# A change to a kernel

A Trainium2 kernel in raw Bass. Each change is traced through the code before it is run; then its result is given, and at the end why.

## The inputs

From the reference program:

~~~python
kernel_name = 'mk_early_fusion_embed_d2_tok_img1024_r4_03e2ab'
~~~

The reference program's inputs, by name, type and shape:

~~~text
x: float32 [16, 256, 256, 1]
x_txt: int32 [16, 32]
L0_tok_Wa: float32 [1024, 1]
L0_tok_ba: float32 [1]
L0_tok_Wd1: float32 [3072, 3]
L0_tok_bd1: float32 [3]
L0_tok_Wd2: float32 [12288, 3]
L0_tok_bd2: float32 [3]
L0_tok_Wd3: float32 [49152, 3]
L0_tok_bd3: float32 [3]
L0_txt_weight: float32 [50257, 256]
L0_txt_lora_A: float32 [50257, 8]
L0_txt_lora_B: float32 [8, 256]
L0_attn_Wq: float32 [256, 1024]
L0_attn_bq: float32 [1024]
L0_attn_Wk: float32 [256, 1024]
L0_attn_bk: float32 [1024]
L0_attn_Wv: float32 [256, 1024]
L0_attn_bv: float32 [1024]
L0_attn_Wo: float32 [1024, 256]
L0_attn_bo: float32 [256]
L0_ffn_g1: float32 [256]
L0_ffn_Wq: float32 [256, 256]
L0_ffn_Wdkv: float32 [256, 128]
L0_ffn_Wuk: float32 [128, 256]
L0_ffn_Wuv: float32 [128, 256]
L0_ffn_Wo: float32 [256, 256]
L0_ffn_g2: float32 [256]
L0_ffn_gate_w: float32 [256, 8]
L0_ffn_w1: float32 [8, 256, 512]
L0_ffn_w2: float32 [8, 512, 256]
L1_attn_U: float32 [256, 32]
L1_ffn_gate_w: float32 [256, 16]
L1_ffn_gate_b: float32 [16]
L1_ffn_ew1: float32 [16, 256, 512]
L1_ffn_ew3: float32 [16, 256, 512]
L1_ffn_ew2: float32 [16, 512, 256]
L1_ffn_sw1: float32 [2, 256, 512]
L1_ffn_sw3: float32 [2, 256, 512]
L1_ffn_sw2: float32 [2, 512, 256]
~~~

## The kernel

This version passes the check below. Parts that the changes do not touch are left out, as marked.

~~~python
from contextlib import ExitStack
import concourse.bass as bass
import numpy as np
from concourse import mybir
ALU = mybir.AluOpType
ACT = mybir.ActivationFunctionType
AX = mybir.AxisListType
F32 = mybir.dt.float32
F32R = mybir.dt.float32r
BF16 = mybir.dt.bfloat16
I32 = mybir.dt.int32
B, IMG, TXT, D = 16, 256, 32, 256
S = IMG + TXT
TR = 96
NJ = S // TR
NT = B * NJ
NTOK = B * S
KD = D // 128
LN_EPS, RMS_EPS = 1e-5, 1e-6
BANK = 512
NEG = -1e30
class Tally:
    def __init__(self, sem, per, ahead=0):
        self.sem, self.per, self.ahead = sem, per, ahead
    def now(self, b, n):
        assert isinstance(b, int) or self.ahead + n > 0
        return b * self.per + (self.ahead + n)
    def before(self, b, n):
        assert self.ahead + n > self.per
        return b * self.per + (self.ahead + n - self.per)
def wait(eng, tally, b, n):
    if isinstance(b, int) and b * tally.per + tally.ahead + n <= 0:
        return
    eng.wait_ge(tally.sem, tally.now(b, n))
class Chain:
    def __init__(self, eng, sem):
        self.eng, self.sem, self.n = eng, sem, 0
# ... lines 38 to 42 left out
    def __init__(self, eng, sem, per, ahead=0):
        self.eng, self.tally, self.n = eng, Tally(sem, per, ahead), 0
# ... lines 45 to 53 left out
def slot(b, j=None):
    return bass.ds(b * NJ, NJ) if j is None else bass.ds(b * NJ + j, 1)
# ... lines 56 to 61 left out
def split_low(dve, to, src, high):
    return dve.tensor_tensor(to, src, high.bitcast(F32), ALU.subtract)
# ... lines 64 to 69 left out
def stage_front(nc, A, keep, sem, sb, pb):
    ident = keep["ident"]
# ... lines 72 to 75 left out
    low = sb("low", [128, 1024], F32)
    high = sb("high", [128, 1024], F32)
# ... lines 78 to 105 left out
    ident_done, same_done = keep["ident_done"], sem("same_done")
# ... lines 107 to 109 left out
    text_done, rows_done, text_stored = sem("text_done"), sem("rows_done"), sem("text_stored")
# ... lines 111 to 113 left out
    with nc.Block() as block:
# ... lines 115 to 181 left out
        def _(dve):
# ... lines 183 to 241 left out
            def synthesise(src, lv, t, dst, cols):
                n = 512 >> 2 * lv
                rows = n // cols
# ... lines 245 to 272 left out
class Heads:
    def __init__(self, nc, sem, sb, pb, name, n_heads, lead, pack, causal, split, use, ring):
        self.nh, self.lead, self.pack, self.causal, self.split, self.use, self.ring = n_heads, lead, pack, causal, split, use, ring
        self.gw = 128 // pack
        self.prob = sb(name + "_prob", [TR, 2, NJ, S], F32)
        self.prob_t = sb(name + "_prob_t", [TR, 2, 2 if split else 1, NJ, S], F32R if split else F32)
        self.neg_max = sb(name + "_neg_max", [TR, 2, NJ], F32)
        self.row_sum = sb(name + "_row_sum", [TR, 2, NJ], F32)
        self.inv_sum = sb(name + "_inv_sum", [TR, 2, NJ], F32)
        self.p_t_all = pb(f"{name}_p_t", [TR, NJ, BANK], F32)
        self.p_t = [self.p_t_all[:, kt] for kt in range(NJ)]
        self.p_o = pb(name + "_p_o", [128, BANK], F32)
        n = n_heads
        self.scored = Tally(sem(name + "_scored"), NJ * n)
        self.max_done = Tally(sem(name + "_max_done"), NJ * n)
        self.exp_done = Tally(sem(name + "_exp_done"), NJ * n)
        self.inv_done = Tally(sem(name + "_inv_done"), n)
        self.scaled = Tally(sem(name + "_scaled"), NJ * n)
        self.turned = Tally(sem(name + "_turned"), n)
        self.na = 1 if split else 2
        self.copied = Tally(sem(name + "_copied"), self.na * n)
        self.copied2 = Tally(sem(name + "_copied2"), n)
        self.weighted = Tally(sem(name + "_weighted"), n)
        self.heads_out = Tally(sem(name + "_heads_out"), n // pack)
# ... lines 297 to 299 left out
        for hd in range(self.nh if isinstance(b, int) else self.lead, self.nh + self.lead):
            step(hd)
    def pe_scores(self, pe, b, hd, claim, q, k, mask=None):
# ... lines 303 to 311 left out
    def pe_turn(self, pe, b, hd, ident):
        wait(pe, self.copied, b, self.na * hd)
        wait(pe, self.copied2, b, hd)
        for j in range(NJ):
            wait(pe, self.scaled, b, NJ * hd + j + 1)
            for kt in range(j + 1 if self.causal else NJ):
                mm = pe.transpose(self.p_t[kt][:, TR * j:TR * j + TR],
                                  self.prob[:, hd % 2, j, TR * kt:TR * kt + TR], ident[0:TR, 0:TR])
        mm.then_inc(self.turned.sem, 1)
# ... lines 321 to 323 left out
        at = self.gw * (hd % self.pack)
        for kt in range(NJ):
# ... lines 326 to 337 left out
    def pe_steps(self, pe, b, claim, q, k, v, ident, mask=None, extra=None, late=None):
# ... lines 339 to 371 left out
        for kt in range(self.na):
# ... lines 373 to 401 left out
    def dve_copy(self, dve, b, hd):
        self.copies(dve, b, hd)
        if self.split:
            wait(dve, self.copied, b, hd + 1)
            split_low(dve, self.prob_t[:, hd % 2, 1], self.p_t_all[:, :, 0:S], self.prob_t[:, hd % 2, 0]).then_inc(self.copied2.sem, 1)
            return
        n0 = 2 * TR if self.causal else 0
        dve.tensor_copy(self.prob_t[:, hd % 2, 0, 2, n0:S], self.p_t[2][:, n0:S]).then_inc(self.copied2.sem, 1)
    def dve_out(self, dve, b, hd, out):
        if hd % self.pack == self.pack - 1:
            to, bias = out(hd // self.pack)
            wait(dve, self.weighted, b, hd + 1)
            if bias is None:
                dve.tensor_copy(to, self.p_o[:, 0:S]).then_inc(self.heads_out.sem, 1)
            else:
                dve.tensor_scalar(to, self.p_o[:, 0:S], bias, None, ALU.add).then_inc(self.heads_out.sem, 1)
# ... lines 418 to 422 left out
    def dve_steps(self, dve, b, out, extra=None, late=None):
        def step(hd):
# ... lines 425 to 430 left out
            self.dve_copy(dve, b, hd)
            if not (isinstance(b, int) and hd == self.nh):
                self.dve_out(dve, b, hd - 1, out)
            if hd in (late or {}):
# ... lines 435 to 448 stand in the diff
        self.t0 = BANK - 5 * TR
        self.col = [0, 3 * TR, 5 * TR]
        self.scored = Tally(sem(name + "_scored"), NJ * n)
        self.max_done = Tally(sem(name + "_max_done"), NJ * n)
# ... lines 453 to 460 stand in the diff
    def steps(self, b, step):
        for hd in range(self.nh if isinstance(b, int) else self.lead, self.nh + self.lead):
            step(hd)
    def place(self, hd, j):
        u = self.use(hd) + (j == 2)
        at = TR if j == 1 else 0
        return self.ring[u % len(self.ring)][0:TR, at:at + TR * (j + 1)]
    def pe_scores(self, pe, b, hd, claim, q, k, mask):
        for j in range(NJ):
            if j != 1:
                claim(pe, b, self.use(hd) + (j == 2))
            to = self.place(hd, j)
            for part in range(2):
# ... lines 474 to 480 stand in the diff
                at = self.t0 + self.col[kt] + TR * (j - kt)
# ... lines 482 to 508 stand in the diff
    def act_exps(self, act, b, hd):
# ... lines 510 to 512 left out
            act.activation(self.prob[:, hd % 2, self.row[j]:self.row[j] + TR * (j + 1)], self.place(hd, j), ACT.Exp,
                           bias=self.neg_max[:, hd % 2, j:j + 1]).then_inc(self.exp_done.sem, 1)
# ... lines 515 to 527 stand in the diff
                self.act_out(act, b, hd - 2)
            self.act_exps(act, b, hd + 1)
# ... lines 530 to 535 left out
    def dve_max(self, dve, b, hd):
        wait(dve, self.exp_done, b, NJ * (hd - 1))
# ... lines 538 to 551 stand in the diff
        def step(hd):
# ... lines 553 to 558 stand in the diff
class Ring:
    def __init__(self, banks, freed):
        self.banks, self.freed = banks, freed
        assert len(freed) % len(banks) == 0
    def bank(self, u):
        return self.banks[u % len(self.banks)]
# ... lines 565 to 573 left out
class Norm:
    def __init__(self, sem, sb, name, ahead):
        self.stats = sb(name + "_stats", [TR, NJ, 6], F32)
        self.mv = sb(name + "_mv", [TR, NJ, 2], F32)
        self.stats_done = Tally(sem(name + "_stats_done"), NJ, ahead * NJ)
        self.stats_seen = sem(name + "_stats_seen")
        self.mv_done = Tally(sem(name + "_mv_done"), NJ, ahead * NJ)
        self.power = Power(sem, sb, name, ahead)
    def dve_stats(self, dve, src, at):
# ... lines 583 to 585 left out
        dve.sem_inc(self.stats_seen, 1)
# ... lines 587 to 595 left out
class Power:
    def __init__(self, sem, sb, name, ahead):
        self.inv = sb(name + "_inv", [TR, NJ], F32)
        self.eps_done = Tally(sem(name + "_eps_done"), 1, ahead)
        self.done = Tally(sem(name + "_inv_done"), 1, ahead)
# ... lines 601 to 613 left out
def stage_attention(nc, A, keep, sem, sb, pb):
    h, ident = keep["h"], keep["ident"]
    NH, HD = 16, 64
    E = NH * HD
    KE = E // 128
# ... lines 619 to 629 left out
    q_t = sb("q_t", [128, 2, 2, 2, S], F32R)
    k_t = sb("k_t", [128, 2, 2, S], F32R)
    v = sb("v", [TR, 2, 2, NJ, 3, HD], F32R)
    o_t = sb("o_t", [128, 2, S], F32)
    raw = sb("raw", [128, 2, E], F32)
    banks = [pb(f"ring{i}", [128, BANK], F32) for i in range(4)]
    LEAD = 2
# ... lines 637 to 642 left out
    for hd in steps:
# ... lines 644 to 648 left out
    def at_use(*what):
        return order.index(what)
    heads = Heads(nc, sem, sb, pb, "attn", NH, LEAD, 2, False, True, lambda hd: at_use("s", hd, 0), banks)
    q_high, q_low = Tally(sem("q_high"), KE), Tally(sem("q_low"), KE)
    k_high, k_low = Tally(sem("k_high"), KE), Tally(sem("k_low"), KE)
    v_high, v_low = Tally(sem("v_high"), KE), Tally(sem("v_low"), KE)
# ... lines 655 to 662 left out
    ring = Ring(banks, freed)
    qk_full, v_full = Tally(sem("qk_full"), 2 * KE), Tally(sem("v_full"), KE)
    out_done = Tally(sem("out_done"), 2 * KE)
# ... lines 666 to 670 left out
    zero = sb("zero_rows", [128, 1, D], F32)
# ... lines 672 to 678 left out
    with nc.Block() as block:
# ... lines 680 to 713 left out
        def _(act):
# ... lines 715 to 725 left out
            def qk_parts(m):
                def parts(act, b):
                    wait(act, qk_full, b, 2 * m + 1)
                    for i in range(2):
                        r = slice(HD * i, HD * i + HD)
                        ins = act.activation(q_t[r, m % 2, i, 0], ring.bank(at_use("q", m))[r, 0:S], ACT.Identity, bias=bq[r, m % KE:m % KE + 1])
# ... lines 732 to 736 left out
            def v_parts(m):
                def parts(act, b):
                    wait(act, v_full, b, m + 1)
                    wait(act, heads.weighted, b, 2 * m - 2)
                    for j in range(NJ):
                        ins = split_high(act, v[:, m % 2, 0, j, 0::2], full_v(m, j))
# ... lines 743 to 754 left out
        def _(pe):
# ... lines 756 to 765 left out
            def project_qk(m):
                def both(pe, b):
# ... lines 768 to 837 left out
        def _(dve):
# ... lines 839 to 849 left out
            def qk_parts(m):
                def parts(dve, b):
                    wait(dve, q_high, b, m + 1)
                    for i in range(2):
                        r = slice(HD * i, HD * i + HD)
                        ins = biased_low(q_t[r, m % 2, i, 1], ring.bank(at_use("q", m))[r, 0:S], bq[r, m % KE:m % KE + 1], q_t[r, m % 2, i, 0])
# ... lines 856 to 877 left out
            def v_parts(m):
                def parts(dve, b):
                    wait(dve, v_high, b, m + 1)
                    for j in range(NJ):
                        ins = split_low(dve, v[:, m % 2, 1, j, 0::2], full_v(m, j), v[:, m % 2, 0, j, 0::2])
                    ins.then_inc(v_low.sem, 1)
                return parts
            def add(m):
                def parts(dve, b):
                    wait(dve, h_done, b, 2 * m)
                    for i, tiles in enumerate(halves):
                        n = tiles.stop - tiles.start
                        wait(dve, out_done, b, 2 * m + i + 1)
                        to = h[:, bass.ds(b * NJ + tiles.start, n)]
                        part = ring.bank(at_use("o", m, i))[0:TR, 0:D * n].rearrange("p (j d) -> p j d", j=n)
                        dve.tensor_tensor(to, part, to, ALU.add).then_inc(h_done.sem, 1)
# ... lines 894 to 905 left out
            with dve.Fori(0, B) as b:
                heads.dve_steps(dve, b, out, extra, late)
def stage_latent(nc, A, keep, sem, sb, pb):
    h, rows, ident, logits = keep["h"], keep["rows"], keep["ident"], keep["logits0"]
# ... lines 910 to 919 stand in the diff
    wdkv = sb("lwdkv", [128, 2, KD, 128], F32R)
    wo = sb("lwo", [128, KD, D], F32)
    low_rows = sb("low_rows", [128, 1], F32)
# ... lines 923 to 927 left out
    ident_b = sb("ident_b", [TR, TR], BF16)
# ... lines 929 to 947 stand in the diff
    LEAD = 8
    R_AT, C_AT = 11, 12
    q_at = {13: KE, 15: KE + 1, 17: KE + 2, 19: KE + 3}
# ... lines 951 to 955 left out
    for hd in range(LEAD, NH + LEAD):
        order += [("s", hd + 1, i) for i in range(2)]
        for n, at in (("q", q_at), ("k", k_at), ("v", v_at)):
# ... lines 959 to 964 left out
        order += [("z", z_at[hd])] if hd in z_at else []
# ... lines 966 to 976 stand in the diff
    logits_done = Tally(sem("logits_done"), 1, 1)
    r_t_high, r_t_done = Tally(sem("r_t_high"), KD, KD), Tally(sem("r_t_done"), KD, KD)
    halves = (slice(0, 2), slice(2, NJ))
    empties = {"q": lambda m: (q_done, m + 1), "k": lambda m: (k_done, m + 1), "v": lambda m: (v_done, m + 1),
               "s": lambda hd, i: (heads.exp_done, NJ * hd + 2 + i), "o": lambda i: (x1_done, 2 + i),
# ... lines 982 to 987 left out
    ring = Ring(banks, freed)
# ... lines 989 to 996 left out
    sq2_done = Tally(sem("sq2_done"), NJ)
# ... lines 998 to 1004 stand in the diff
    w_in, consts, padded = sem("lat_w_in"), sem("lat_consts"), sem("padded")
    weights_high, weights_padded, pool_seen = sem("weights_high"), sem("weights_padded"), sem("pool_seen")
    with nc.Block() as block:
        @block.sync
        def _(sp):
            sp.dma_start(wq0[:, :, :], rows_of(A["L0_ffn_Wq"])).then_inc(w_in, 16)
            sp.dma_start(wdkv0[:, :, :], rows_of(A["L0_ffn_Wdkv"])).then_inc(w_in, 16)
            sp.dma_start(wuk0[:, :], A["L0_ffn_Wuk"]).then_inc(w_in, 16)
            sp.dma_start(wuv0[:, :], A["L0_ffn_Wuv"]).then_inc(w_in, 16)
# ... lines 1014 to 1018 left out
        def _(pool):
            pool.memset(low_of[:, :], -1.0).then_inc(padded, 1)
            pool.wait_ge(padded, 1)
            pool.affine_select(out=low_of[:, :], in_=low_of[:, :], compare_op=ALU.is_ge, fill=0.0, base=-HD,
                               pattern=[[-HP, 4]], channel_multiplier=1).then_inc(padded, 1)
            pool.wait_ge(padded, 2)
            pool.affine_select(out=low_of[:, :], in_=low_of[:, :], compare_op=ALU.is_ge, fill=0.0, base=HP - 1,
                               pattern=[[HP, 4]], channel_multiplier=-1).then_inc(padded, 1)
# ... lines 1027 to 1032 stand in the diff
            pool.affine_select(out=ident_b[:, :], in_=ident_b[:, :], compare_op=ALU.not_equal, fill=1.0, base=0,
                               pattern=[[-1, TR]], channel_multiplier=1).then_inc(consts, 1)
# ... lines 1035 to 1051 stand in the diff
            act.sem_inc(heads.out_done.sem, heads.out_done.ahead)
            def mean_squares(src, to, at, src_done, done):
# ... lines 1054 to 1057 left out
            def t_copies(act, b):
                for k in range(KD):
                    act.wait_ge(turned_t.sem, turned_t.now(b, k + 1))
                    act.activation(t_t[:, k], ring.bank(at_use("t", k))[:, 0:S], ACT.Copy).then_inc(t_t_done.sem, 1)
            def o_copies(act, b):
                for k in range(KD):
                    act.wait_ge(turned_o.sem, turned_o.now(b, k + 1))
                    act.activation(o_t[:, k], ring.bank(at_use("w", k))[:, 0:S], ACT.Copy).then_inc(o_t_done.sem, 1)
# ... lines 1066 to 1070 left out
            def c_part(act, b):
                wait(act, c_full, b, 2)
                split_high(act, c_t[:, 0], ring.bank(at_use("c", 0))[:, 0:S]).then_inc(c_high.sem, 1)
            def k_part(m):
                def part(act, b):
                    wait(act, k_full, b, m + 1)
                    split_high(act, k_t[:, 0, m % KE], ring.bank(at_use("k", m))[:, 0:S]).then_inc(k_high.sem, 1)
# ... lines 1078 to 1080 left out
            for k in range(KD):
                act.activation(wq[:, 0, k], wq0[:, k], ACT.Copy, scale=HD ** -0.5).then_inc(weights_high, 1)
# ... lines 1083 to 1101 left out
        def _(pe):
# ... lines 1103 to 1141 left out
            def project_v(m):
                def project(pe, b):
# ... lines 1144 to 1146 left out
                    for j in range(NJ):
                        mm = matmul3(pe, ring.bank(u)[0:TR, 128 * j:128 * j + 128], parts(c_t, slice(TR * j, TR * j + TR)), parts(wuv, cols),
                                     True, True)
                    mm.then_inc(v_full.sem, 1)
                return project
            def turn_z(g):
# ... lines 1153 to 1159 stand in the diff
                    wait(pe, heads.z_done, b, 2 * k + 2)
                    u = at_use("w", k)
                    ring.claim(pe, b, u)
                    for j in range(NJ):
                        mm = pe.transpose(ring.bank(u)[:, TR * j:TR * j + TR], o_rows[:, j, 128 * k:128 * k + 128], ident[0:TR, 0:TR])
# ... lines 1165 to 1175 left out
            def router(pe, b):
# ... lines 1177 to 1179 left out
                for j in range(NJ):
                    for k in range(KD):
                        mm = pe.matmul(ring.bank(u)[0:TR, NE * j:NE * j + NE], t_t[:, k, TR * j:TR * j + TR], gate[:, k],
                                       start=k == 0, stop=k == KD - 1)
                mm.then_inc(gated.sem, 1)
# ... lines 1185 to 1199 stand in the diff
            turn(xr, xr_done, turned_r, "r", at_first)
            pe.wait_ge(consts, 7)
            pe.wait_ge(weights_padded, 13)
            pe.wait_ge(w_in, 16 * 8)
            project_c(pe, -1)
            wait(pe, c_done, -1, 2)
            for m in range(KE, 2 * KE):
# ... lines 1207 to 1212 stand in the diff
            heads.pe_scores(pe, -1, NH, claim, q(-1), keys, masks)
            heads.pe_steps(pe, -1, claim, q(-1), keys, values(-1), ident, masks, None, {22: turn_z(4)})
            wait(pe, heads.exp_done, -1, NJ * (NH + LEAD + 1))
            extra = {}
            for hd in range(LEAD, NH + LEAD):
# ... lines 1218 to 1222 left out
            late[O_AT] = result
            late[T_AT] = join(lambda pe, b: turn(t_rows, t_done, turned_t, "t", at_now(b), b), late[T_AT])
# ... lines 1225 to 1230 stand in the diff
            dve.sem_inc(logits_done.sem, logits_done.ahead)
            def prepare(tile, row, at):
# ... lines 1233 to 1238 stand in the diff
            def r_low(at):
                for k in range(KD):
                    dve.wait_ge(r_t_high.sem, at(r_t_high, k + 1))
                    dve.scalar_tensor_tensor(out=r_t[:, 1, k], in0=ring.bank(at_use("r", k))[:, 0:S], scalar=g1[:, k:k + 1],
# ... lines 1243 to 1255 stand in the diff
            prepare(lambda j: h[:, j:j + 1], lambda j: rows[:, j:j + 1], at_first)
            prepare2(lambda j: rows[:, j:j + 1], at_first)
            dve.wait_ge(w_in, 16 * 8)
            dve.wait_ge(weights_high, 5)
            for k in range(KD):
                ins = dve.scalar_tensor_tensor(out=wq[:, 1, k], in0=wq0[:, k], scalar=HD ** -0.5, in1=wq[:, 0, k].bitcast(F32),
                                               op0=ALU.mult, op1=ALU.subtract)
            ins.then_inc(weights_padded, 1)
            split_low(dve, wuk[:, 1], wuk0[:, :], wuk[:, 0]).then_inc(weights_padded, 1)
            split_low(dve, wuv[:, 1], wuv0[:, :], wuv[:, 0]).then_inc(weights_padded, 1)
            split_low(dve, wdkv[:, 1], wdkv0[:, :, :], wdkv[:, 0]).then_inc(weights_padded, 1)
            r_low(at_first)
            def c_copy(dve, b):
                wait(dve, c_high, b, 2)
                split_low(dve, c_t[:, 1], ring.bank(at_use("c", 0))[:, 0:S], c_t[:, 0]).then_inc(c_done.sem, 1)
            def q_stack(m):
                def stack(dve, b):
# ... lines 1273 to 1285 stand in the diff
                    wait(dve, k_high, b, m + 1)
                    split_low(dve, k_t[:, 1, m % KE], ring.bank(at_use("k", m))[:, 0:S], k_t[:, 0, m % KE]).then_inc(k_done.sem, 1)
                return copy
            def v_copy(m):
# ... lines 1290 to 1298 stand in the diff
                    i, n = j // 2, j % 2
                    dve.wait_ge(out_full.sem, out_full.now(b, i + 1))
                    to = rows[:, slot(b, j)]
                    dve.tensor_tensor(to, ring.bank(at_use("o", i))[0:TR, D * n:D * n + D].unsqueeze(1), to, ALU.add).then_inc(x1_done.sem, 1)
            def routed_rows(dve, b):
                dve.wait_ge(rms2.done.sem, rms2.done.now(b, 1))
                for j in range(NJ):
                    dve.scalar_tensor_tensor(out=t_rows[:, j:j + 1], in0=rows[:, slot(b, j)], scalar=rms2.inv[:, j:j + 1],
                                             in1=g2[:, :].unsqueeze(1), op0=ALU.mult, op1=ALU.mult).then_inc(t_done.sem, 1)
# ... lines 1308 to 1339 left out
class Routing:
    def __init__(self, sem, sb, pb, name, n_experts, slots):
        self.ne = n_experts
        shape = [TR, NT, n_experts]
        self.work = sb(name + "_work", shape, F32)
        self.pick = sb(name + "_pick", shape, F32)
        self.first = sb(name + "_first", shape, F32)
        self.second = sb(name + "_second", shape, F32)
        self.top = sb(name + "_top", [TR, 2, NT], F32)
        self.best = sb(name + "_best", [TR, NT], F32)
        self.mask = sb(name + "_mask", shape, F32)
        self.place = sb(name + "_place", shape, F32)
        self.total = sb(name + "_total", [128, NT, n_experts], F32)
        self.until = sb(name + "_until", [128, NT, n_experts], F32)
        self.rank = sb(name + "_rank", [TR, n_experts], F32)
        self.tri = sb(name + "_tri", [TR, TR], F32)
        self.ones = sb(name + "_ones", [128, 128], F32)
        self.slot_f = sb(name + "_slot_f", [TR, 2, NT], F32)
        self.slot = slots
        half = NT // 2 if NT * n_experts > BANK else NT
        self.halves = [slice(a, a + half) for a in range(0, NT, half)]
        self.p_before = [pb(f"{name}_p_before{i}", [128, BANK], F32) for i in range(len(self.halves))]
        self.p_total = [pb(f"{name}_p_total{i}", [128, BANK], F32) for i in range(len(self.halves))]
        self.consts = sem(name + "_consts")
        self.mask_ready, self.counted = sem(name + "_mask_ready"), sem(name + "_counted")
        self.n_counts = 0
# ... lines 1366 to 1376 left out
        for i, (src, to) in enumerate(((scores, self.first), (self.work[:, :, :], self.second))):
# ... lines 1378 to 1388 left out
        for i, part in enumerate(self.halves):
# ... lines 1390 to 1397 left out
        for i, part in enumerate(self.halves):
# ... lines 1399 to 1405 left out
        for i, part in enumerate(self.halves):
# ... lines 1407 to 1413 left out
class Experts:
    def __init__(self, nc, sem, sb, pb, name, tile_rows, turns, per_set, gated, fixed=False, n_raw=2, n_x=2):
        self.r, self.n, self.turns, self.per_set, self.gated, self.fixed = tile_rows, 3 * tile_rows, turns, per_set, gated, fixed
        self.ct = f = 2 * per_set
        self.n_x = n_x
        r, n = self.r, self.n
        self.x = sb(name + "_x", [r, n_x, 3, D], F32)
        self.x_t = sb(name + "_x_t", [128, 2, 2, KD, n], F32R)
        shapes = [[KD, 512], [KD, 512], [4, D]] if gated else [[KD, 512], [4, D]]
        self.pieces = range(len(shapes))
        sets = 1 if fixed else 2
        self.w = [sb(f"{name}_w{p}", [128, sets, 2, *shape], F32R) for p, shape in enumerate(shapes)]
        self.raw = [sb(f"{name}_raw{i}", [128, 1024], F32) for i in range(n_raw)]
        self.act = sb(name + "_act", [128, 2, n], F32)
        self.hid_a = sb(name + "_hid_a", [128, 2, 2, 2, n], F32R)
        self.hid_b = sb(name + "_hid_b", [128, 2, 2, n], F32R)
        self.y = sb(name + "_y", [r, 2, 3, D], F32) if not fixed else None
        self.p_x = [pb(f"{name}_p_x{k}", [128, BANK], F32) for k in range(2)]
        self.p_g = [pb(f"{name}_p_g{k}", [128, BANK], F32) for k in range(2)]
        self.p_u = [pb(f"{name}_p_u{k}", [128, BANK], F32) for k in range(2)] if gated else None
        self.p_y = [pb(f"{name}_p_y{k}", [128, BANK], F32) for k in range(2)]
        self.x_in = [Tally(sem(f"{name}_x_in{u}"), 16 * f // n_x) for u in range(n_x)]
        self.y_out = [Tally(sem(f"{name}_y_out{u}"), 16 * f // 2, 1) for u in range(2)]
        self.raw_in = [[Tally(sem(f"{name}_raw_in{p}_{u}"), 16) for u in range(2)] for p in self.pieces]
        self.w_high = [Tally(sem(f"{name}_w_high{p}"), 2) for p in self.pieces]
        self.w_low = [Tally(sem(f"{name}_w_low{p}"), 2, 2) for p in self.pieces]
        self.turned = Tally(sem(name + "_turned"), f, 2)
        self.x_high = Tally(sem(name + "_x_high"), 2 * f)
        self.x_low = Tally(sem(name + "_x_low"), 2 * f, 2)
        self.up_full = Tally(sem(name + "_up_full"), 4 * f, 4 * f)
        self.act_done = Tally(sem(name + "_act_done"), 4 * f, 4)
        self.prod_done = Tally(sem(name + "_prod_done"), 4 * f, 4)
        self.hid_high = Tally(sem(name + "_hid_high"), 4 * f, 4)
        self.hid_low = Tally(sem(name + "_hid_low"), 4 * f, 4)
        self.y_full = Tally(sem(name + "_y_full"), 3 * f, 3 * f)
        self.y_done = Tally(sem(name + "_y_done"), 3 * f, 3)
# ... lines 1450 to 1496 left out
        before = len(self.pieces) * s + p - len(self.raw)
# ... lines 1498 to 1506 left out
    def pe_turn(self, pe, b, i, ident):
        u = i % self.n_x
        pe.wait_ge(self.x_in[u].sem, self.x_in[u].now(b, 16 * (i // self.n_x + 1)))
        pe.wait_ge(self.x_low.sem, self.x_low.now(b, 2 * i))
        for k in range(KD):
            for j in range(3):
                mm = pe.transpose(self.p_x[k][:, self.r * j:self.r * (j + 1)], self.x[:, u, j, 128 * k:128 * k + 128], ident[0:self.r, 0:self.r])
        mm.then_inc(self.turned.sem, 1)
# ... lines 1515 to 1533 left out
        for p, to in ((0, self.p_g), (1, self.p_u)) if self.gated else ((0, self.p_g),):
# ... lines 1535 to 1552 left out
    def dve_up(self, dve, b, i, c, low=True):
        high = self.hid(i, 0, c)
# ... lines 1555 to 1573 left out
        at = slice(self.r * j, self.r * (j + 1))
# ... lines 1575 to 1620 left out
        for low in (False, True):
# ... lines 1622 to 1687 left out
        ahead = self.n_x + 1
        for i in range(ahead):
            self.x_load(sp, 0, i, x_of(0, i))
        whole = self.turns - 1 - (ahead > self.ct)
# ... lines 1692 to 1713 left out
    def __init__(self, sem, sb, name, slots, weight, ahead, bufs=1):
        self.g = sb(name + "_g", [TR, bufs, 2, NJ, D], F32)
        self.slots, self.weight, self.bufs = slots, weight, bufs
        self.here = [Tally(sem(f"{name}_here{u}"), 16 * 2 * NJ, 16 * 2 * NJ * ahead) for u in range(bufs)]
        self.added = Tally(sem(name + "_added"), 2 * NJ, 2 * NJ * ahead)
# ... lines 1719 to 1737 left out
def stage_experts0(nc, A, keep, sem, sb, pb):
    rows, ident, logits = keep["rows"], keep["ident"], keep["logits0"]
    NE, R = 8, 128
# ... lines 1741 to 1862 left out
def stage_distance(nc, A, keep, sem, sb, pb):
    h, rows, ident, logits = keep["h"], keep["rows"], keep["ident"], keep["logits1"]
    R, NE = 32, 16
# ... lines 1866 to 1869 left out
    zero = sb("zero5", [TR, NJ, D], F32)
# ... lines 1871 to 1874 left out
    q_t = sb("dq_t", [3 * R, S], F32)
    k_t = sb("dk_t", [3 * R, S], F32)
    prob = sb("dprob", [TR, NJ, S], F32)
    prob_t = sb("dprob_t", [TR, NJ, S], F32)
    neg_max = sb("dneg_max", [TR, NJ], F32)
    row_sum = sb("drow_sum", [TR, NJ], F32)
    inv_sum = sb("dinv_sum", [TR, NJ], F32)
    p_s = [pb(f"dp_s{j}", [TR, BANK], F32) for j in range(NJ)]
    p_t = [pb(f"dp_t{j}", [TR, BANK], F32) for j in range(NJ)]
# ... lines 1884 to 1893 left out
    inv_done, h_done = Tally(sem("dinv_done"), 1), Tally(sem("dh_done"), NJ)
# ... lines 1895 to 1897 left out
    w_in, consts, pool_seen = sem("dist_w_in"), sem("dist_consts"), sem("dpool_seen")
# ... lines 1899 to 2082 left out
def shared_expert(nc, A, keep, sem, e, pool_work, slots=None, weight=None):
    h, rows, ident = keep["h"], keep["rows"], keep["ident"]
    with ExitStack() as inner:
        sb = lambda name, shape, dt: inner.enter_context(nc.sbuf_tensor(name, shape, dt))
        pb = lambda name, shape, dt: inner.enter_context(nc.psum_tensor(name, shape, dt))
# ... lines 2088 to 2130 left out
def stage_experts1(nc, A, keep, sem, sb, pb):
    rows, ident, logits = keep["rows"], keep["ident"], keep["logits1"]
    xs, ys = keep["xs"], keep["ys"]
    NE, R = 16, 120
# ... lines 2135 to 2261 left out
    with ExitStack() as inner:
# ... lines 2263 to 2265 left out
        with nc.Block() as block:
# ... lines 2267 to 2273 left out
            def _(pool):
                with pool.Fori(0, ex.turns) as b:
                    for s in range(2):
                        for p, name in enumerate(("ew1", "ew3", "ew2")):
                            ex.raw_free(pool, b, s, p)
                            pool.sem_inc(rseen, 1)
# ... lines 2280 to 2294 left out
    shared_expert(nc, A, keep, sem, 1, None, gather_slot, weight)
STAGES = (stage_front, stage_attention, stage_latent, stage_experts0, stage_distance, stage_experts1)
def build(nc, A, out):
    with ExitStack() as whole:
        def sem(name):
            return whole.enter_context(nc.semaphore(name))
        def big(name):
            return whole.enter_context(nc.sbuf_tensor(name, [TR, NT + NJ, D], F32))
# ... lines 2303 to 2309 stand in the diff
            "h0": nc.dram_tensor("h0", [NTOK, D], F32).ap(),
# ... lines 2311 to 2313 left out
        }
# ... lines 2315 to 2320 stand in the diff
                stage_sems = []
# ... lines 2322 to 2324 left out
                sb = lambda name, shape, dt: here.enter_context(nc.sbuf_tensor(name, shape, dt))
                pb = lambda name, shape, dt: here.enter_context(nc.psum_tensor(name, shape, dt))
                stage(nc, A, keep, stage_sem, sb, pb)
# ... lines 2328 to 2335 left out
def by_partition(w):
    e, rows, n = w.shape
    return w.reshape(e, rows // 128, 128, n).transpose(0, 2, 1, 3)
def doubled_heads(w):
    rows, n = w.shape
# ... lines 2341 to 2343 left out
def kernel(**inputs):
# ... lines 2345 to 2348 left out
    for name in _INS:
# ... lines 2350 to 2352 left out
        A[name] = nc.dram_tensor(f"in_{name}", a.shape, mybir.dt.from_np(a.dtype), kind="ExternalInput").ap()
# ... lines 2354 to 2356 left out
~~~

## The check

Each version is built for the chip and then run in the instruction-level simulator with its race detector on. The run must end, and the outputs must be finite and agree with the reference within bounds. A version can fail by a data race, a semaphore race, a deadlock, NaN or inf, wrong values, a read of memory that it has not written, or a refusal by the build. The simulator fills memory that was never written with NaN and refuses most reads of bytes that still belong to an earlier tile.

## Change 1, to the kernel above

~~~diff
--- before.py
+++ after.py
@@ -435,14 +435,15 @@
                 late[hd](dve, b)
         self.steps(b, step)
 class CausalHeads:
-    def __init__(self, sem, sb, pb, name, n_heads, lead, width, use, ring):
-        self.nh, self.lead, self.hw, self.use, self.ring = n_heads, lead, width, use, ring
+    def __init__(self, sem, sb, pb, name, n_heads, lead, dim, use, ring):
+        self.nh, self.lead, self.hd, self.use, self.ring = n_heads, lead, dim, use, ring
         n = n_heads
         self.prob = sb(name + "_prob", [TR, 2, 2 * S], F32)
-        self.prob_t = sb(name + "_prob_t", [TR, 2, 2 * S], F32)
+        self.prob_t = sb(name + "_prob_t", [TR, 2, 2, 2 * S], F32R)
         self.row = [0, TR, 3 * TR]
         self.neg_max = sb(name + "_neg_max", [TR, 2, NJ], F32)
-        self.o_g = sb(name + "_o_g", [128, 2, S], F32)
+        self.o_g = sb(name + "_o_g", [128, 4, S], F32)
+        self.rows = 72
         self.inv_sum = sb(name + "_inv_sum", [TR, 2, NJ, 4, 1], F32)
         self.p_t = pb(f"{name}_p_t", [TR, 2 * BANK], F32)
         self.p_o = [pb(f"{name}_p_o{i}", [128, BANK], F32) for i in range(2)]
@@ -453,8 +454,9 @@
         self.exp_done = Tally(sem(name + "_exp_done"), NJ * n)
         self.turned = Tally(sem(name + "_turned"), n)
         self.copied = Tally(sem(name + "_copied"), n)
+        self.copied2 = Tally(sem(name + "_copied2"), n)
         self.weighted = Tally(sem(name + "_weighted"), n)
-        self.out_done = Tally(sem(name + "_out_done"), n // 4, 2)
+        self.out_done = Tally(sem(name + "_out_done"), n // 2, 2)
         self.turned_z = Tally(sem(name + "_turned_z"), n // 4, 2)
         self.inv_done = Tally(sem(name + "_inv_done"), n // 4)
         self.z_done = Tally(sem(name + "_z_done"), n // 4, 2)
@@ -474,7 +476,7 @@
                 pe.matmul(to, q(hd, j), k(hd, part, TR * (j + 1)), start=part == 0, stop=False)
             pe.matmul(to[:, TR * j:TR * j + TR], mask[0], mask[1], start=False, stop=True).then_inc(self.scored.sem, 1)
     def pe_turn(self, pe, b, hd, ident):
-        wait(pe, self.copied, b, hd)
+        wait(pe, self.copied2, b, hd)
         for j in range(NJ):
             wait(pe, self.exp_done, b, NJ * hd + j + 1)
             for kt in range(j + 1):
@@ -482,27 +484,32 @@
                 mm = pe.transpose(self.p_t[:, at:at + TR], self.prob[:, hd % 2, self.row[j] + TR * kt:self.row[j] + TR * kt + TR], ident[0:TR, 0:TR])
         mm.then_inc(self.turned.sem, 1)
     def pe_values(self, pe, b, hd, v):
-        g, at = hd // 4, self.hw * (hd % 4)
-        if hd % 4 == 0:
+        g = hd // 2
+        if hd % 2 == 0:
             wait(pe, self.out_done, b, g - 1)
-        wait(pe, self.copied, b, hd + 1)
+        wait(pe, self.copied2, b, hd + 1)
         for kt in range(NJ):
-            mm = pe.matmul(self.p_o[g % 2][at:at + self.hw, TR * kt:S], v(hd, kt), self.prob_t[:, hd % 2, self.col[kt]:self.col[kt] + S - TR * kt],
-                           start=kt == 0, stop=kt == NJ - 1)
+            for part in range(2):
+                mm = pe.matmul(self.p_o[g % 2][0:self.rows, TR * kt:S], v(hd, kt),
+                               self.prob_t[:, hd % 2, part, self.col[kt]:self.col[kt] + S - TR * kt],
+                               start=kt == 0 and part == 0 and hd % 2 == 0, stop=kt == NJ - 1 and part == 1 and hd % 2 == 1)
         mm.then_inc(self.weighted.sem, 1)
-    def pe_turn_z(self, pe, b, g, bank, ident):
-        wait(pe, self.out_done, b, g + 1)
-        for j in range(NJ):
-            mm = pe.transpose(bank[0:TR, 128 * j:128 * j + 128], self.o_g[:, g % 2, TR * j:TR * j + TR], ident[:, :])
+    def pe_join(self, pe, b, z, bank, both):
+        w = 2 * (self.hd + 1)
+        wait(pe, self.out_done, b, 2 * z + 2)
+        for g in range(2 * z, 2 * z + 2):
+            for j in range(NJ):
+                at = w * (2 * j + g % 2)
+                mm = pe.matmul(bank[0:TR, at:at + w], self.o_g[0:self.rows, g % 4, TR * j:TR * j + TR], both[:, :, :], start=True, stop=True)
         mm.then_inc(self.turned_z.sem, 1)
     def pe_steps(self, pe, b, claim, q, k, v, ident, mask, extra=None, late=None):
         def step(hd):
             self.pe_scores(pe, b, hd + 1, claim, q, k, mask)
             if hd in (extra or {}):
                 extra[hd](pe, b)
+            self.pe_turn(pe, b, hd, ident)
             if not (isinstance(b, int) and hd == self.nh):
                 self.pe_values(pe, b, hd - 1, v)
-            self.pe_turn(pe, b, hd, ident)
             if hd in (late or {}):
                 late[hd](pe, b)
         self.steps(b, step)
@@ -515,13 +522,13 @@
     def act_copy(self, act, b, hd):
         wait(act, self.turned, b, hd + 1)
         wait(act, self.weighted, b, hd - 1)
-        act.activation(self.prob_t[:, hd % 2], self.p_t[:, self.t0:self.t0 + 2 * S], ACT.Copy).then_inc(self.copied.sem, 1)
+        act.activation(self.prob_t[:, hd % 2, 0], self.p_t[:, self.t0:self.t0 + 2 * S], ACT.Copy).then_inc(self.copied.sem, 1)
     def act_out(self, act, b, hd):
-        if hd % 4 == 3:
-            g = hd // 4
+        if hd % 2 == 1:
+            g = hd // 2
             wait(act, self.weighted, b, hd + 1)
-            wait(act, self.turned_z, b, g - 1)
-            act.activation(self.o_g[:, g % 2], self.p_o[g % 2][:, 0:S], ACT.Copy).then_inc(self.out_done.sem, 1)
+            wait(act, self.turned_z, b, g // 2 - 1)
+            act.activation(self.o_g[0:self.rows, g % 4], self.p_o[g % 2][0:self.rows, 0:S], ACT.Copy).then_inc(self.out_done.sem, 1)
     def act_steps(self, act, b, extra=None, late=None):
         def step(hd):
             if not (isinstance(b, int) and hd < self.nh + 2):
@@ -538,14 +545,17 @@
         for j in range(NJ):
             wait(dve, self.scored, b, NJ * hd + max(j + 1, 2))
             dve.tensor_reduce(self.neg_max[:, hd % 2, j:j + 1], self.place(hd, j), AX.X, ALU.max, negate=True).then_inc(self.max_done.sem, 1)
-    def dve_divide(self, dve, b, g, bank, to):
-        z = bank[0:TR, 0:NJ * 128].rearrange("p (j h d) -> p j h d", j=NJ, d=self.hw)
-        w = self.hw // 2
-        inv = self.inv_sum[:, g % 2]
-        wait(dve, self.turned_z, b, g + 1)
-        dve.reciprocal(inv, z[:, :, :, w:w + 1]).then_inc(self.inv_done.sem, 1)
-        wait(dve, self.inv_done, b, g + 1)
-        dve.tensor_tensor(to, z[:, :, :, 0:w], inv.to_broadcast([TR, NJ, 4, w]), ALU.mult).then_inc(self.z_done.sem, 1)
+    def dve_copy(self, dve, b, hd):
+        wait(dve, self.copied, b, hd + 1)
+        split_low(dve, self.prob_t[:, hd % 2, 1], self.p_t[:, self.t0:self.t0 + 2 * S], self.prob_t[:, hd % 2, 0]).then_inc(self.copied2.sem, 1)
+    def dve_divide(self, dve, b, z, bank, to):
+        w = self.hd
+        out = bank[0:TR, 0:NJ * 4 * (w + 1)].rearrange("p (j h d) -> p j h d", j=NJ, d=w + 1)
+        inv = self.inv_sum[:, z % 2]
+        wait(dve, self.turned_z, b, z + 1)
+        dve.reciprocal(inv, out[:, :, :, w:w + 1]).then_inc(self.inv_done.sem, 1)
+        wait(dve, self.inv_done, b, z + 1)
+        dve.tensor_tensor(to, out[:, :, :, 0:w], inv.to_broadcast([TR, NJ, 4, w]), ALU.mult).then_inc(self.z_done.sem, 1)
     def dve_first(self, dve):
         self.dve_max(dve, -1, self.nh)
     def dve_steps(self, dve, b, extra=None, late=None):
@@ -553,6 +563,7 @@
             self.dve_max(dve, b, hd + 1)
             if hd in (extra or {}):
                 extra[hd](dve, b)
+            self.dve_copy(dve, b, hd)
             if hd in (late or {}):
                 late[hd](dve, b)
         self.steps(b, step)
@@ -910,10 +921,6 @@
     NH, HD, HP = 16, 16, 32
     KE = NH * HP // 128
     NE = 8
-    wq0 = sb("lwq0", [128, KD, 2 * D], F32)
-    wuk0 = sb("lwuk0", [128, 2 * D], F32)
-    wuv0 = sb("lwuv0", [128, D], F32)
-    wdkv0 = sb("lwdkv0", [128, KD, 128], F32)
     wq = sb("lwq", [128, 2, KD, 2 * D], F32R)
     wuk = sb("lwuk", [128, 2, 2 * D], F32R)
     wuv = sb("lwuv", [128, 2, D], F32R)
@@ -929,19 +936,21 @@
     minus_half = sb("minus_half3", [TR, NJ], F32)
     ln_eps = sb("ln_eps3", [TR, NJ], F32)
     rms_eps = sb("rms_eps3", [TR, NJ], F32)
-    zero = sb("zero", [TR, NJ, D], F32)
+    zero = sb("zero", [TR, 1, D], F32)
     squares = sb("squares", [TR, NJ, D], F32)
     mean_sq = sb("mean_sq", [TR, NJ], F32)
     mean_sq2 = sb("mean_sq2", [TR, NJ], F32)
     xr = sb("xr", [TR, NJ, D], F32)
-    t_rows = sb("t_rows", [TR, NJ, D], F32)
+    t_rows = xr
     r_t = sb("r_t", [128, 2, KD, S], F32R)
     t_t = sb("t_t", [128, KD, S], F32)
     c_t = sb("c_t", [128, 2, S], F32R)
-    q_high = sb("lq_high", [128, S], F32R)
+    HV = 36
+    q_mix = sb("lq_mix", [128, 2, S], F32R)
+    both = sb("both_parts", [2 * HV, 2, HD + 1], F32)
     q_t = sb("lq_t", [128, NH, S], F32R)
     k_t = sb("lk_t", [128, 2, KE, S], F32R)
-    v = sb("lv", [TR, NJ, NH, HP], F32)
+    v = sb("lv", [TR, NJ, NH, 2 * HV], F32R)
     o_rows = sb("lo_rows", [TR, NJ, D], F32)
     o_t = sb("lo_t", [128, KD, S], F32)
     banks = [pb(f"lring{i}", [128, BANK], F32) for i in range(4)]
@@ -966,11 +975,18 @@
         order += [("g", 0)] if hd == G_AT else []
     def at_use(*what):
         return order.index(what)
-    heads = CausalHeads(sem, sb, pb, "lat", NH, LEAD, HP, lambda hd: at_use("s", hd, 0), banks)
+    heads = CausalHeads(sem, sb, pb, "lat", NH, LEAD, HD, lambda hd: at_use("s", hd, 0), banks)
+    flat = lambda tile: tile.rearrange("p a s -> p (a s)")
+    wq0 = flat(heads.o_g[:, :, :])[:, 0:KD * 2 * D].rearrange("p (k n) -> p k n", k=KD)
+    wuk0 = flat(o_t[:, :, :])[:, 0:2 * D]
+    wuv0 = flat(t_t[:, :, :])[:, 0:D]
+    wdkv0 = flat(t_t[:, :, :])[:, D:2 * D].rearrange("p (k n) -> p k n", k=KD)
     c_high, k_high = Tally(sem("lc_high"), 1), Tally(sem("lk_high"), KE)
     c_done, q_done, k_done, v_done = (Tally(sem("l" + n), per) for n, per in
                                       (("c_done", 1), ("q_done", KE), ("k_done", KE), ("v_done", 2)))
     q_rounded = Tally(sem("q_rounded"), KE)
+    q_stacked = [Tally(sem(f"q_stacked{i}"), 64 * KE // 2) for i in range(2)]
+    v_high = Tally(sem("lv_high"), 2)
     o_t_done = Tally(sem("lo_t_done"), KD)
     x1_done = Tally(sem("x1_done"), NJ, NJ)
     t_t_done = Tally(sem("t_t_done"), KD, KD)
@@ -998,7 +1014,7 @@
     xr_done = Tally(sem("xr_done"), NJ, NJ)
     t_done = Tally(sem("t_done"), NJ)
     h_done = Tally(sem("lh_done"), 1)
-    rows_done = Tally(sem("lrows_done"), 1)
+    rows_done = Tally(sem("lrows_done"), 1, 1)
     norm = Norm(sem, sb, "ln2", ahead=1)
     rms1 = Power(sem, sb, "rms1", ahead=1)
     rms2 = Power(sem, sb, "rms2", ahead=0)
@@ -1027,6 +1043,7 @@
             for t, x in ((minus_half, -0.5), (ln_eps, LN_EPS), (rms_eps, RMS_EPS), (mask, 0.0), (ident_b, 0.0)):
                 pool.memset(t[:, :], x).then_inc(consts, 1)
             pool.wait_ge(weights_padded, 1)
+            pool.sem_inc(rows_done.sem, rows_done.ahead)
             pool.wait_ge(consts, 5)
             pool.affine_select(out=mask[:, :], in_=mask[:, :], compare_op=ALU.is_ge, fill=NEG, base=0,
                                pattern=[[-1, TR]], channel_multiplier=1).then_inc(consts, 1)
@@ -1035,17 +1052,27 @@
             def prepare(at):
                 norm.pool_inverse(pool, ln_eps, minus_half, at)
                 rms1.pool_inverse(pool, mean_sq[:, :], sq_done, rms_eps, minus_half, at)
+            def stack_q(b, m):
+                wait(pool, q_done, b, m + 1)
+                pool.sem_inc(pool_seen, 1)
+                for i in range(4):
+                    r = slice(HP * i, HP * i + HP)
+                    pool.dma_start(q_t[r, 4 * (m % KE) + i], q_mix[r, m % 2]).then_inc(q_stacked[m % 2].sem, 16)
             prepare(at_first)
+            for m in range(KE, 2 * KE):
+                stack_q(-1, m)
             with pool.Fori(0, B) as b:
                 prepare(at_turn(b))
+                for hd in range(LEAD, NH + LEAD):
+                    if hd in q_at:
+                        stack_q(b, q_at[hd])
                 rms2.pool_inverse(pool, mean_sq2[:, :], sq2_done, rms_eps, minus_half, at_now(b))
-                pool.wait_ge(x1_done.sem, x1_done.now(b, NJ))
+                pool.wait_ge(t_done.sem, t_done.now(b, NJ))
                 pool.sem_inc(pool_seen, 1)
                 pool.tensor_tensor(h[:, slot(b)], h[:, slot(b)], rows[:, slot(b)], ALU.add).then_inc(h_done.sem, 1)
                 pool.wait_ge(h_done.sem, h_done.now(b, 1))
-                pool.wait_ge(t_done.sem, t_done.now(b, NJ))
                 pool.sem_inc(pool_seen, 1)
-                pool.tensor_tensor(rows[:, slot(b)], t_rows[:, :, :], zero[:, :, :], ALU.add).then_inc(rows_done.sem, 1)
+                pool.tensor_tensor(rows[:, slot(b)], t_rows[:, :, :], zero[:, :, :].to_broadcast([TR, NJ, D]), ALU.add).then_inc(rows_done.sem, 1)
         @block.scalar
         def _(act):
             act.sem_inc(t_t_done.sem, t_t_done.ahead)
@@ -1153,7 +1180,7 @@
                 def turn_group(pe, b):
                     u = at_use("z", g)
                     claim(pe, b, u)
-                    heads.pe_turn_z(pe, b, g, ring.bank(u), ident)
+                    heads.pe_join(pe, b, g, ring.bank(u), both)
                 return turn_group
             def turn_o(pe, b):
                 for k in range(KD):
@@ -1185,15 +1212,18 @@
             def q(b):
                 def part(hd, j):
                     if j == 0 and hd % 4 == 0:
-                        wait(pe, q_done, b, hd // 4 + 1)
+                        m = hd // 4
+                        wait(pe, q_stacked[m % 2], b, 64 * (m // 2 + 1))
                         wait(pe, k_done, b, hd // 4 + 1)
                     return q_t[:, hd % NH, TR * j:TR * j + TR]
                 return part
+            v_flat = v[:, :, :, :].rearrange("p j h d -> p j (h d)")
             def values(b):
                 def part(hd, kt):
                     if hd % 8 == 0 and kt == 0:
                         wait(pe, v_done, b, hd // 8 + 1)
-                    return v[:, kt, hd % NH]
+                    first = HV * (2 * (hd % NH) - hd % 2)
+                    return v_flat[:, kt, first:first + 2 * HV]
                 return part
             keys = lambda hd, part, n: k_t[:, part, hd % NH // 4, 0:n]
             masks = (ident_b[:, :], mask[:, :])
@@ -1207,6 +1237,7 @@
                 for project, done in ((project_q, q_done), (project_k, k_done)):
                     project(m)(pe, -1)
                     wait(pe, done, -1, m + 1)
+                wait(pe, q_stacked[m % 2], -1, 64 * (m // 2 + 1))
             for m in range(2, 4):
                 project_v(m)(pe, -1)
                 wait(pe, v_done, -1, m + 1)
@@ -1225,6 +1256,7 @@
             late[G_AT] = router
             with pe.Fori(0, B) as b:
                 heads.pe_steps(pe, b, ring.claim, q(b), keys, values(b), ident, masks, extra, late)
+            pe.matmul(heads.p_o[0][0:heads.rows, 0:S], v_flat[:, 0, 0:heads.rows], heads.prob_t[:, 0, 0, 0:S], start=False, stop=True)
         @block.vector
         def _(dve):
             dve.sem_inc(x1_done.sem, x1_done.ahead)
@@ -1233,6 +1265,7 @@
                 norm.dve_stats(dve, tile, at)
                 norm.dve_apply(dve, tile, row, at, xn_done)
             def prepare2(row, at):
+                dve.wait_ge(rows_done.sem, at(rows_done, 0))
                 dve.wait_ge(rms1.done.sem, at(rms1.done, 1))
                 for j in range(NJ):
                     dve.tensor_scalar(xr[:, j:j + 1], row(j), rms1.inv[:, j:j + 1], None, ALU.mult).then_inc(xr_done.sem, 1)
@@ -1243,13 +1276,18 @@
                                              in1=r_t[:, 0, k].bitcast(F32), op0=ALU.mult, op1=ALU.subtract).then_inc(r_t_done.sem, 1)
             dve.memset(zero[:, :, :], 0.0).then_inc(weights_padded, 1)
             dve.wait_ge(weights_padded, 1)
-            dve.memset(t_t[:, 0:1], 0.0).then_inc(weights_padded, 1)
-            dve.wait_ge(weights_padded, 2)
-            for hd in range(0, NH, 4):
-                dve.tensor_copy(q_t[:, hd:hd + 4], t_t[:, 0:1].to_broadcast([128, 4, S])).then_inc(weights_padded, 1)
-            dve.memset(v[:, :, :, :], 0.0).then_inc(weights_padded, 1)
-            dve.wait_ge(weights_padded, 7)
-            dve.memset(v[:, :, :, HD:HD + 1], 1.0).then_inc(weights_padded, 1)
+            dve.wait_ge(keep["ident_done"], 2)
+            q_blocks = q_t[:, :, :].rearrange("p h s -> p (h s)").rearrange("p (n s) -> p n s", s=TR)
+            for n in range(0, NH * NJ, 12):
+                dve.tensor_scalar(q_blocks[:, n:n + 12], ident[:, 0:TR].unsqueeze(1).to_broadcast([128, 12, TR]), 0.0, None, ALU.mult)\
+                   .then_inc(weights_padded, 1)
+            dve.tensor_scalar(v[:, :, :, 2 * HD], zero[:, :, 0:NH].to_broadcast([TR, NJ, NH]), 1.0, None, ALU.add).then_inc(weights_padded, 1)
+            for j in range(NJ):
+                ins = dve.tensor_copy(v[:, j, :, 2 * HD + 1:2 * HV], zero[:, :, 0:2 * HV - 2 * HD - 1].to_broadcast([TR, NH, 2 * HV - 2 * HD - 1]))
+            ins.then_inc(weights_padded, 1)
+            halves_of = ident[0:2 * HV, 0:2 * HV].rearrange("p (h n) -> p h n", h=2)
+            dve.tensor_tensor(both[:, :, 0:HD], halves_of[:, :, 0:HD], halves_of[:, :, HD:2 * HD], ALU.add)
+            dve.tensor_copy(both[:, :, HD:HD + 1], halves_of[:, :, 2 * HD:2 * HD + 1]).then_inc(weights_padded, 1)
             dve.wait_ge(padded, 3)
             dve.tensor_reduce(low_rows[:, :], low_of[:, :], AX.X, ALU.add).then_inc(weights_padded, 1)
             dve.sem_inc(heads.z_done.sem, heads.z_done.ahead)
@@ -1273,13 +1311,12 @@
                     wait(dve, q_full, b, m + 1)
                     wait(dve, q_done, b, m)
                     full = ring.bank(at_use("q", m))
-                    dve.tensor_copy(q_high[:, :], full[:, 0:S]).then_inc(q_rounded.sem, 1)
+                    mix = q_mix[:, m % 2]
+                    wait(dve, q_stacked[m % 2], b, 64 * (m // 2))
+                    dve.tensor_copy(mix, full[:, 0:S]).then_inc(q_rounded.sem, 1)
                     wait(dve, q_rounded, b, m + 1)
-                    for i in range(4):
-                        r = slice(HP * i, HP * i + HP)
-                        ins = dve.scalar_tensor_tensor(out=q_t[r, 4 * (m % KE) + i], in0=q_high[r, :].bitcast(F32), scalar=low_rows[r, :],
-                                                       in1=full[r, 0:S], op0=ALU.mult, op1=ALU.add)
-                    ins.then_inc(q_done.sem, 1)
+                    dve.scalar_tensor_tensor(out=mix, in0=mix.bitcast(F32), scalar=low_rows[:, :],
+                                             in1=full[:, 0:S], op0=ALU.mult, op1=ALU.add).then_inc(q_done.sem, 1)
                 return stack
             def k_copy(m):
                 def copy(dve, b):
@@ -1290,9 +1327,11 @@
                 def copy(dve, b):
                     wait(dve, v_full, b, m + 1)
                     n = NH // 2
-                    dve.tensor_copy(v[:, :, n * (m % 2):n * (m % 2) + n, 0:HD],
-                                    ring.bank(at_use("v", m))[0:TR, 0:NJ * 128].rearrange("p (j h d) -> p j h d", j=NJ, d=HD))\
-                       .then_inc(v_done.sem, 1)
+                    full = ring.bank(at_use("v", m))[0:TR, 0:NJ * 128].rearrange("p (j h d) -> p j h d", j=NJ, d=HD)
+                    high, low = (v[:, :, n * (m % 2):n * (m % 2) + n, HD * part:HD * part + HD] for part in range(2))
+                    dve.tensor_copy(high, full).then_inc(v_high.sem, 1)
+                    wait(dve, v_high, b, m + 1)
+                    split_low(dve, low, full, high).then_inc(v_done.sem, 1)
                 return copy
             def add(dve, b):
                 for j in range(NJ):
@@ -2303,7 +2342,6 @@
         keep = {
             "ident": whole.enter_context(nc.sbuf_tensor("ident", [128, 128], F32)),
             "logits0": whole.enter_context(nc.sbuf_tensor("logits0", [TR, NT + NJ, 8], F32)),
-            "logits1": whole.enter_context(nc.sbuf_tensor("logits1", [TR, NT + NJ, 16], F32)),
             "slots0": whole.enter_context(nc.sbuf_tensor("slots0", [TR, 2, NT], I32)),
             "weight0": whole.enter_context(nc.sbuf_tensor("weight0", [TR, 2, NT + NJ], F32)),
             "ident_done": sem("ident_done"),
@@ -2315,6 +2353,8 @@
         for stage in STAGES:
             if stage is stage_attention:
                 keep["h"] = big("h")
+            if stage is stage_distance:
+                keep["logits1"] = whole.enter_context(nc.sbuf_tensor("logits1", [TR, NT + NJ, 16], F32))
             if stage is stage_latent:
                 keep["rows"] = big("rows")
             with ExitStack() as here:
~~~

### Trace

1. Hunks in order.
- `CausalHeads` state: `prob_t` becomes `[TR,2,2,2*S]` F32R. `o_g` gets 4 slots, `rows` = 72, and `copied2` is new. `out_done` is now per pair of heads.
- PE: `pe_turn` and `pe_values` wait on `copied2`. Values accumulate two parts and two heads in one `p_o` bank. `pe_join` replaces `pe_turn_z`, and turn now precedes values.
- ACT: `act_copy` writes part 0, and `act_out` runs per pair.
- DVE: `dve_copy` is new and `dve_divide` is reshaped.
- Latent buffers: raw weights alias `o_g`, `o_t` and `t_t`. `zero` shrinks, `t_rows = xr`, and `q_mix`, `both` and a wider `v` appear.
- Semaphores: `q_stacked` and `v_high` are new, and `rows_done` gets ahead 1.
- Pool: `stack_q` DMAs are new, and the `t_done` wait moves before the first add, in place of the `x1_done` wait.
- PE program: new waits, overlapping `v_flat` slices, and one matmul after the loop.
- DVE program: new padding, `q_stack`, `v_copy` and a `rows_done` wait.
- Build: `logits1` is allocated later.

2. Do the `v` slices pair up? `first = HV * (2 * (hd % NH) - hd % 2)`. Head 0 gives 0:72: high, low, one and zeros of its own block. Head 1 gives 36:108: 36 zeros of head 0, then 36 columns of head 1. Head 15 gives 1044:1116, inside 1152. Even heads fill rows 0:36 of the output and odd heads rows 36:72. The columns 33:72 come from `2 * HD + 1:2 * HV`, which is 39 wide, as is its source.

3. Accumulation. `start` is set only at kt 0, part 0, even head, over all 288 columns. The odd head adds with no second clear. In the prologue (b = -1, steps 16 to 23) values run for 16 to 22. The loop (steps 8 to 23) runs values 7 to 22. Head 22 has g = 11 and bank 1. Head 7 has g = 3, also bank 1, so the open pair continues correctly.

4. `both` and the join. `both[p,h,d]` is 1 at p = 36h+d and p = 36h+16+d, and column 16 takes p = 36h+32. The `at` values are 34*(2j + g%2), ending at 204 of 512 columns. `dve_divide` reads (j, 4, 17), which is the same layout.

5. Counts. `copied2`: 8 in the prologue, and `now(-1,24)` = 8. `out_done`: 2 + 3 (g = 8, 9, 10) = 5, and g = 3 in the loop makes 6 = `now(0,4)`. `act_out` waits `turned_z` at g//2 - 1, which frees the pair of slots used two z earlier. Padding: zero 1, q_t 4, v 2, both 1, low_rows 1, weights 4, total 13. That matches `wait_ge(weights_padded, 13)`.

6. `prob_t` reuse. `act_copy` waits `weighted` hd-1, then `dve_copy` waits `copied` hd+1, so part 1 inherits that order. The transpose into `p_t` waits `copied2` hd, which covers both readers of the previous head.

7. `q_stacked`. Per turn 128. With b = -1, m = 4: DVE waits 0, four DMAs make 64, and PE waits -128 + 192 = 64. m = 6: DVE waits 64, PE 128. With b = 0, m = 4: DVE waits 128, PE 192. Only full totals are used, and the next DMA set of that parity cannot begin before the previous one landed. Does a DMA overwrite a `q_t` row still being read? m = 7 is projected at step 19 after scores of head 20. Heads 12 to 15 are past, and `q_full` to `q_done` orders the DMA. Pool issue keeps the F32R copy on the software path, where the Trainium skill's DMA page allows casts.

8. Aliases. `wq0` needs 1024 of 1152 columns, `wuk0` 512 of 576, and `wuv0` with `wdkv0` 512 of 576. `act_out` overwrites `o_g` only after `weighted`, and PE passed 13 first. `xr` is rewritten in `prepare2` after `rows_done` of the previous turn, which the Pool increments after reading `t_rows`. The bodies of `at_first` and `at_turn` are left out. The ahead of 1 fits the other tallies of that preparation.

9. Space per partition. Growth: v 7680, prob_t 4608, o_g 2304, q_mix 1152, both 136, total 15880. Removed: raw weights 8192, zero 2048, t_rows 3072, logits1 3264, total 16576. The sum falls.

10. The matmul after the loop: `pe.matmul(heads.p_o[0][0:heads.rows, 0:S], ... start=False, stop=True)`. Its inputs are settled: `prob_t` slot 0 was last written for head 22, waited by `pe_values(22)`. Head 0's `v` block was waited at head 16. The output is bank 0, although by step 3 the open pair (head 22) is in bank 1.

11. Who last reads bank 0? Pair g = 10 (heads 20, 21), read by `act_out(21)` in ACT step 23: `act.activation(self.o_g[0:self.rows, g % 4], self.p_o[g % 2][0:self.rows, 0:S]...)`. Does PE learn of that read? In step 23 `pe_turn(23)` waits `exp_done` of head 23, from ACT step 22. `pe_values(22)` waits `copied2` 23, resting on `act_copy(22)`, again ACT step 22. Its `out_done` wait is g-1 = 10, which with ahead 2 means g = 9 was evacuated. Join z = 4 waits `out_done` 10, the same value. None covers g = 10, and the added matmul has no wait.

12. Could another line close it? `late[G_AT] = router` may wait on ACT's transposed rows. If those were copied in ACT step 23, after `act_out(21)`, that would order the read. The values of `G_AT` and `T_AT` and router's first lines are left out. `late[T_AT]` already holds an entry to join, which fits step 22 beside z = 4. ACT copies there would precede `act_out(21)`. Inside the loop the next user of bank 0, head 8, waits `out_done` 3; only the tail lacks this wait.

13. Consequence. A TensorE write and a ScalarE read of one bank and quadrant may overlap, which the Trainium skill's PSUM page calls a collision even at disjoint columns. The values of g = 10 after the last turn feed nothing needed, so numbers would stay right and the failure would be the race itself.

14. Weighing. Layout, tallies, aliases and space close. The one access with no printed ordering is the tail matmul on `p_o[0]` against `act_out(21)`. The forecast is a data race there, with real doubt because the router's waits are unseen.

Verdict before the run: it fails with a data race (chance of passing: 45 in 100).

### Result

The version failed with a data race.

~~~text
PsumBankConflict: PSUM bank conflict (core 0): PE WRITE(lat_p_o0) and the earlier Activation READ(lat_p_o0) both use PSUM bank 6, partitions 0-31, and nothing orders them: the earlier instruction is Activation instruction #4126 and engine PE is only synchronized with Activation instructions through #4125.
Prior Instruction I-3947 : ACT Activation wait:S[lat_turned_z]>=R[Activation_tmp_3783] out=[dt.float32@lat_o_g_set+576:[[1152, 72], [1, 288]]] in=[dt.float32@lat_p_o0_set:[[512, 72], [1, 288]], 0, 1, 0] func=ActivationFunctionType.Copy  update:S[lat_out_done]++1
Current Instruction I-5142 :  PE Matmult out=[dt.float32@lat_p_o0_set:[[512, 72], [1, 288]]] in=[dt.float32r@lat_prob_t_set:[[2304, 96], [1, 288]], dt.float32r@lv_set:[[3456, 96], [1, 72]]] start_tensor_calc=False stop_tensor_calc=True tile_size=(128, 128) tile_position=(0, 0) 
~~~

## Trying a fix

Step 11 found this fault: matmul I-5142 writes `lat_p_o0` beside I-3947, `act_out(21)`, Activation #4126, while PE is synchronized only through #4125. Step 10 shows the open pair in bank 1. The closing write must name `heads.p_o[1]`; a wait would still close the wrong bank.

~~~diff
--- before.py
+++ after.py
@@ -1257,5 +1257,5 @@
             with pe.Fori(0, B) as b:
                 heads.pe_steps(pe, b, ring.claim, q(b), keys, values(b), ident, masks, extra, late)
-            pe.matmul(heads.p_o[0][0:heads.rows, 0:S], v_flat[:, 0, 0:heads.rows], heads.prob_t[:, 0, 0, 0:S], start=False, stop=True)
+            pe.matmul(heads.p_o[1][0:heads.rows, 0:S], v_flat[:, 0, 0:heads.rows], heads.prob_t[:, 0, 0, 0:S], start=False, stop=True)
         @block.vector
         def _(dve):
~~~

Head 22 opened pair g = 11 in `p_o[1]` after waiting `out_done` through g = 9, the last ACT read of that bank. The closing matmul follows it in PE order over the same 72 rows and 288 columns, and nothing reads its result. No count or space changes. The remaining risk is a fault in a later stage, such as the moved `logits1`, that the stop at this matmul hid; the run had already passed the loop. Chance of passing: 87 in 100.

The patched version passed the check.

The run confirms that the closing matmul on `heads.p_o[1]` meets no unordered access and that the check finds no fault in a later stage, the moved `logits1` included. The patched version was not run on a chip. The patch cures the fault: the PE write leaves the bank that Activation may still be reading. It adds no wait and gives up no part of the change. No other printed place needs mending.

## Why change 1 failed

The rule that decides the case is that two engines' accesses to one PSUM bank and quadrant must be ordered, whatever their columns; the Trainium skill's PSUM page states it. Before the change no matmul followed the loop, and `pe_values` waits on `out_done` before each new group.

By that page an overlap on the chip raises `PSUM_COLLISION`, completes with status 1004 and mostly spoils the read. The spoiled values would feed no output, but the error status is harm. Whether the two overlap in time was not run.

The trace in hindsight. Steps 10 and 11 decided it, and both hold: the open pair sits in bank 1, while pair 10's read of bank 0 has no ordering to PE. The recounts hold: 13 for `weights_padded`, `out_done` 5 after the prologue and 6 = `now(0,4)`, growth 15880 against 16576 removed, and 204 join columns. Step 12 left a doubt on unseen router lines; the failing run settles that they do not order the read. Step 8 read the hidden `at_first` and `at_turn` through the tallies' `ahead`, and the patched version supports that under the simulator. No second fault showed.

To carry over. When a matmul is added after a loop whose accumulators alternate between two PSUM banks, find which bank the last open pair holds. Then check that some wait, direct or through another engine, orders PE after the other engine's last access to the bank written, counting the tally's `ahead`.
